# A change to a kernel

A Trainium2 kernel in raw Bass. Each change is traced through the code before it is run; then its result is given, and at the end why.

## The inputs

The reference program's inputs, by name, type and shape:

~~~text
x: float32 [6250, 128]
src: int32 [200000]
dst: int32 [200000]
L0_gnn_kernel: float32 [256, 128]
L0_gnn_bias: float32 [128]
L1_gnn_Wq: float32 [128, 128]
L1_gnn_bq: float32 [128]
L1_gnn_Wk: float32 [128, 128]
L1_gnn_bk: float32 [128]
L1_gnn_Wv: float32 [128, 128]
L1_gnn_bv: float32 [128]
L1_gnn_gamma: float32 [128]
L1_gnn_beta: float32 [128]
~~~

## The kernel

This version passes the check below. Parts that the changes do not touch are left out, as marked.

~~~python
from contextlib import ExitStack
import numpy as np
import concourse.bass as bass
from concourse import mybir
P = 128
FP32 = mybir.dt.float32
BF16 = mybir.dt.bfloat16
FP16 = mybir.dt.float16
I32 = mybir.dt.int32
ALU = mybir.AluOpType
ACT = mybir.ActivationFunctionType
AX = mybir.AxisListType
N_NODES = 6250
N_EDGES = 200000
D = 128
HEADS = 8
HEAD_DIM = D // HEADS
W = D + HEADS
BINS = -(-N_NODES // P)
NODE_SLOTS = BINS * P
LAST_NODES = N_NODES - (BINS - 1) * P
FULL = N_EDGES // P
TAIL = N_EDGES - FULL * P
COLS = FULL + 2
PAD_SRC = (1 << 14) - 1
T = 122
CHUNKS = -(-COLS // T)
BLK = 8
JS = 16
RB = 4
RANK_GROUPS = -(-BINS // RB)
PB = 6
OB = 42
ROWLEN = RB * T
BIG = 32768
tiles_of = lambda k: min(T, COLS - k * T)
pieces = lambda n, m: [(a, min(a + m, n)) for a in range(0, n, m)]
G = 3
slot_tiles = lambda k: -(-(min((k + 1) * T * P, N_EDGES) - k * T * P) // P)
cuts0 = lambda k: slot_tiles(k) + BINS - 1
groups0 = lambda k: -(-cuts0(k) // G)
members = lambda k, g: min(G, cuts0(k) - g * G)
INC = G * groups0(0) + 2
RING0 = 64
OHR = 6
GLOT = 4
GSEMS = 18
ROW = 3 * D + 2
W0 = D + 1
PAIRS = -(-BINS // 2)
LOT = 8
LOTS = -(-BINS // LOT)
TILES = (N_EDGES + BINS * (P - 1)) // P
RUN = T * P
CAPT = -(-(N_EDGES + RUN + P) // P)
LOCAL = P * P + RUN
RUN_LOT = 12
GROUPS = -(-TILES // G)
TT = 13
SLOT_TILES = TT * P
assert GROUPS * G <= SLOT_TILES and slot_tiles(0) + 1 <= P
assert SLOT_TILES - N_EDGES // P <= P
REGS = 24
RING1 = 8
NT = 4
NODE_STEPS = -(-BINS // NT)
class Count:
    def __init__(self, sem):
        self.sem, self.n = sem, 0
    def inc(self, ins, by=1):
        ins.then_inc(self.sem, by)
        self.n += by
        return self.n
def build(nc, x, src, dst, k0, b0, wq, bq, wk, bk, wv, bv, gamma, beta, out):
    def sb(name, shape, dt):
        return nc.sbuf_tensor(name, shape, dt).__enter__()
    def sbp(phase, name, shape, dt):
        return phase.enter_context(nc.sbuf_tensor(name, shape, dt))
    def sem(name):
        return nc.semaphore(name).__enter__()
# ... lines 81 to 88 stand in the diff
    kv_d = dram("kv_table", [NODE_SLOTS, 2 * D], FP32)
    bank = [nc.psum_tensor(f"bank{i}", [P, 512], FP32).__enter__() for i in range(8)]
    ident = sb("ident", [P, P], FP32)
    identb = sb("identb", [P, P], BF16)
    iota1 = sb("iota1", [P, P], FP32)
    stats = sb("stats", [P, BINS, 6], FP32)
    mv = sb("mv", [P, BINS, 2], FP32)
    rstd = sb("rstd", [P, BINS], FP32)
    nbias = sb("nbias", [P, BINS], FP32)
    k0_s = sb("k0_s", [P, 2, D], FP32)
    wn = sb("wn", [P, 3, D], FP32)
    wT = sb("wT", [P, 3, D], FP32)
    acc = sb("acc", [P, BINS, W], FP32)
    placed = ExitStack()
    vT = sbp(placed, "vT", [P, CHUNKS, P], FP32)
    nat_row = sbp(placed, "nat_row", [P, TT], I32)
    sorting = ExitStack()
    bin_b = sbp(sorting, "bin_b", [P, COLS], FP16)
    pcs = sbp(sorting, "pcs", [P, 2, COLS], FP16)
    lb = sbp(sorting, "lb", [P, CHUNKS, BINS + 1], FP32)
    ones_b = sbp(sorting, "ones_b", [P, P], FP16)
    earlier = sbp(sorting, "earlier", [P, P], FP16)
    rank_w = sbp(sorting, "rank_w", [P, P], FP16)
    sel = sbp(sorting, "sel", [2 * RANK_GROUPS, RANK_GROUPS, P], FP16)
    iota_b = sbp(sorting, "iota_b", [P, BINS, OB], FP16)
    iota_l = sbp(sorting, "iota_l", [P, P], FP16)
    tcol = sbp(sorting, "tcol", [P, 1], FP32)
    tcol_less = sbp(sorting, "tcol_less", [P, 1], FP32)
    tcol_b = sbp(sorting, "tcol_b", [P, 1], BF16)
    iota_i = sbp(sorting, "iota_i", [P, INC], FP32)
    iota_256 = sbp(sorting, "iota_256", [P, INC], FP32)
    bin_at = sbp(sorting, "bin_at", [P, BINS], FP32)
    tile_id = sbp(sorting, "tile_id", [P, TT], FP32)
    got = sbp(sorting, "got", [P, RING0, ROW], BF16)
    xs0 = got[:, :, :].rearrange("p a b -> p (a b)")[:, 0:2 * BINS * D].bitcast(FP32)\
        .rearrange("p (n f) -> p n f", f=D)
    s_zero = sem("s_zero")
    s_x = sem("s_x")
    quads = pieces(TT, 4)
    s_nat = [sem(f"s_nat{i}") for i in range(len(quads))]
    zeros = vT[:, :, :].rearrange("p a b -> p (a b)")
    zero_h = zeros[0:2 * RANK_GROUPS, 0:ROWLEN // 2].bitcast(FP16)
    with ExitStack() as phase:
        src_i = sbp(phase, "src_i", [P, COLS], I32)
        dst_e = sbp(phase, "dst_e", [P, COLS], I32)
        tmp_i = sbp(phase, "tmp_i", [P, COLS], I32)
        s_wl = sem("s_wl")
        s_pad = sem("s_pad")
        s_edge = sem("s_edge")
        s_zset = sem("s_zset")
        s_xpad = sem("s_xpad")
        with nc.Block() as block:
            c_pool = Count(sem("s_const"))
            @block.sync
            def _(sp):
                sp.wait_ge(s_pad, 2)
                with nc.allow_non_contiguous_dma("the last edges, one to a partition"):
                    for a, t in ((src, src_i), (dst, dst_e)):
                        sp.dma_start(t[:, 0:FULL], a[0:FULL * P].rearrange("(p c) -> p c", c=FULL))\
                          .then_inc(s_edge, 16)
                        sp.dma_start(t[0:TAIL, FULL:FULL + 1],
                                     a[FULL * P:N_EDGES].rearrange("(p c) -> p c", c=1)).then_inc(s_edge, 16)
                sp.wait_ge(s_xpad, 1)
                head = (BINS - 1) * P
                sp.dma_start(xs0[:, 0:BINS - 1, :],
                             x[0:head, :].rearrange("(n p) f -> p n f", p=P)).then_inc(s_x, 16)
                sp.dma_start(xs0[0:LAST_NODES, BINS - 1, :], x[head:N_NODES, :]).then_inc(s_x, 16)
            @block.scalar
            def _(a):
                for i, w in enumerate((wq, wk, wv)):
                    a.dma_start(wn[:, i, :], w).then_inc(s_wl, 16)
                a.dma_start(k0_s[:, :, :], k0.rearrange("(t p) f -> p t f", p=P)).then_inc(s_wl, 16)
                a.wait_ge(s_wl, 16 * 4)
            @block.gpsimd
            def _(g):
                iota = lambda t, **k: c_pool.inc(g.iota(t, allow_small_or_imprecise_dtypes=True, **k))
                iota(iota_b[:, :, :], pattern=[[1, BINS], [0, OB]], base=0, channel_multiplier=0)
                c_pool.inc(g.memset(earlier[:, :], 1.0))
                c_pool.inc(g.memset(ident[:, :], 0.0))
                c_pool.inc(g.memset(ones_b[:, :], 1.0))
                after(g, c_pool)
                c_pool.inc(g.affine_select(out=ident[:, :], in_=ident[:, :], compare_op=ALU.not_equal,
                                           fill=1.0, base=0, pattern=[[-1, P]], channel_multiplier=1))
                c_pool.inc(g.affine_select(out=earlier[:, :], in_=earlier[:, :], compare_op=ALU.is_gt, fill=0.0,
                                           base=0, pattern=[[1, P]], channel_multiplier=-1))
                g.memset(zeros, 0.0).then_inc(s_zset, 1)
# ... lines 175 to 205 left out
    with ExitStack() as phase:
        table = lambda name, shape, dt: sbp(phase, name, [P] + shape, dt)
        oh = table("oh", [2, BINS, T], FP16)
        cnt_b = table("cnt_b", [BINS], FP16)
        n_of = sbp(phase, "n_of", [BINS, 1], I32)
        nbc_i = sbp(phase, "nbc_i", [BINS, 2], I32)
        nbc = sbp(phase, "nbc", [BINS, 2], FP16)
        lbs = sbp(phase, "lbs", [BINS, CHUNKS], FP32)
        lbs_i = sbp(phase, "lbs_i", [BINS, 1], I32)
        lb2_i = sbp(phase, "lb2_i", [BINS, 2], I32)
# ... lines 216 to 218 left out
        base_i = sbp(phase, "base_i", [BINS, T], I32)
        hl_i = sbp(phase, "hl_i", [BINS, 2, T], I32)
        hl = sbp(phase, "hl", [BINS, 2, 2, T], FP16)
        rows = sbp(phase, "rows", [2 * RANK_GROUPS, 2, RB, T], FP16)
        posg = table("posg", [RANK_GROUPS, T], FP32)
        pos = table("pos", [T], FP32)
        pos_i = table("pos_i", [T], I32)
        dig_i = table("dig_i", [3, T], I32)
        dig = table("dig", [3, T], FP16)
        oh_j = table("oh_j", [JS, T], FP16)
        oh_w = table("oh_w", [BLK, T], FP16)
        pw = table("pw", [2, BLK, T], FP16)
# ... lines 231 to 234 left out
        v_i = table("v_i", [P], I32)
        dst0 = table("dst0", [2, P], I32)
        vt_i = table("vt_i", [P], I32)
        rT = table("rT", [P], BF16)
        te_i = table("te_i", [BINS - 1], I32)
        te = table("te", [BINS - 1], FP32)
        cmp = table("cmp", [2, BINS - 1], FP32)
        cuts = table("cuts", [2], FP32)
        lohi = table("lohi", [2], FP32)
        since = table("since", [INC], FP32)
        pick = table("pick", [INC], BF16)
        binT = table("binT", [BLK, JS], BF16)
        negx = table("negx", [2, INC], FP32)
        slot_f = sbp(phase, "slot_f", [1, INC], I32)
        slot_row = sbp(phase, "slot_row", [1, 2, INC], I32)
        bin0_row = sbp(phase, "bin0_row", [1, 2, INC], I32)
        away = table("away", [2, G, P], BF16)
        oh0 = table("oh0", [OHR, G, P], BF16)
        hn = table("hn", [2, 2, D], FP32)
        hT = table("hT", [2, 2, P], FP32)
        rest = table("rest", [4, 2, D], FP32)
        hk3 = table("hk3", [2 * LOT, ROW], BF16)
        reach = oh[:, :, :, :].rearrange("p a b t -> p (a b t)").bitcast(FP32)[:, 0:TT * BINS]\
            .rearrange("p (n m) -> p n m", m=BINS)
        cum = table("cum", [BINS], FP32)
        nb = table("nb", [BINS], FP32)
        run_row = sbp(phase, "run_row", [1, 2, 2, BINS], I32)
        end_row = sbp(phase, "end_row", [1, BINS], I32)
        tl_i = table("tl_i", [BINS], I32)
        tl = table("tl", [BINS], FP32)
        tend = table("tend", [BINS], FP32)
        step_b = table("step_b", [BINS], FP32)
        ones_t = table("ones_t", [BINS], FP32)
        bt_f = table("bt_f", [TT], FP32)
        bt_i = table("bt_i", [TT], I32)
        moved = table("moved", [TT], FP32)
        s_more = sem("s_more")
        s_num = sem("s_num")
        s_wT = sem("s_wT")
        s_wTr = sem("s_wTr")
        s_var0 = sem("s_var0")
        s_root0 = sem("s_root0")
        s_ln0 = sem("s_ln0")
        s_hn = sem("s_hn")
        s_tr0 = sem("s_tr0")
        s_hT0 = sem("s_hT0")
        s_hk = sem("s_hk")
        s_hi = sem("s_hi")
        s_rest = sem("s_rest")
        s_mid = sem("s_mid")
        s_lo = sem("s_lo")
        s_hkw = sem("s_hkw")
        s_oh = sem("s_oh")
        s_cnt = sem("s_cnt")
        s_cntb = sem("s_cntb")
        s_pre = sem("s_pre")
        s_nb = sem("s_nb")
        s_lb = sem("s_lb")
        s_lbr = sem("s_lbr")
        s_pread = sem("s_pread")
        s_base = sem("s_base")
        s_bw = [sem(f"s_bw{i}") for i in range(2)]
        s_row = [sem(f"s_row{i}") for i in range(2)]
        s_rank = sem("s_rank")
        s_rankr = sem("s_rankr")
        s_val = sem("s_val")
        s_plc = sem("s_plc")
        s_low = sem("s_low")
        s_v = sem("s_v")
        s_dst = sem("s_dst")
        s_vt = sem("s_vt")
        s_vTs = sem("s_vTs")
        s_inc = sem("s_inc")
        s_x0 = sem("s_x0")
        s_rows = sem("s_rows")
        s_away = sem("s_away")
        s_oh0 = sem("s_oh0")
        s_g = [sem(f"s_g{i}") for i in range(GSEMS)]
        s_m0 = sem("s_m0")
        s_a0 = sem("s_a0")
        s_btab = sem("s_btab")
        s_bw2 = sem("s_bw2")
        s_bof = sem("s_bof")
        s_bins = sem("s_bins")
# ... lines 319 to 325 stand in the diff
        steps = [(k, a, b) for k in range(CHUNKS) for a, b in pieces(tiles_of(k), PB)]
        step0 = [sum(len(pieces(tiles_of(i), PB)) for i in range(k)) for k in range(CHUNKS + 1)]
        bins_of = pieces(BINS, RB)
        share = lambda i, n: bins_of[i * RANK_GROUPS // n:(i + 1) * RANK_GROUPS // n] if i < n else []
        group0 = [sum(groups0(i) for i in range(k)) for k in range(CHUNKS + 1)]
        tile0 = [sum(slot_tiles(i) for i in range(k)) for k in range(CHUNKS + 1)]
        added = [sum(cuts0(i) for i in range(k)) + g * G for k in range(CHUNKS) for g in range(groups0(k))]
        lots_of = lambda k: pieces(slot_tiles(k), GLOT)
        lot0 = [sum(len(lots_of(i)) for i in range(k)) for k in range(CHUNKS + 1)]
        lot_size = [b - a for k in range(CHUNKS) for a, b in lots_of(k)]
        arrived = lambda n: 16 * sum(lot_size[n % GSEMS:n + 1:GSEMS])
        last_use = lambda k, t: group0[k] + min((t + BINS - 1) // G, groups0(k) - 1)
        def where(tile):
            k = max(i for i in range(CHUNKS) if tile0[i] <= tile)
            return k, tile - tile0[k]
        step_at = lambda g, n: [i for i in range(n) if 1 + 3 * i // 2 == g]
        stage_at = lambda n, j: 1 + 3 * n // 2 + 2 * j
        turn_groups = lambda k: max(groups0(k - 1) if k else 0,
                                    stage_at(len(pieces(tiles_of(k), PB)), 4) if k < CHUNKS else 0)
        nodes = lambda u: range(2 * u, min(2 * u + 2, BINS))
        first_ranks = [(4 + i, bins_of[a:b]) for i, (a, b) in enumerate(pieces(RANK_GROUPS, 3))]
        NEXT = 4 + len(first_ranks)
        assert NEXT + step0[1] >= PAIRS + 5
        with nc.Block() as block:
            @block.sync
            def _(sp):
                sp.wait_ge(s_zset, 1)
                for i in range(2):
# ... lines 354 to 369 stand in the diff
                    if k >= 2:
                        sp.wait_ge(s_row[k % 2], 16 * (k // 2))
                    sp.dma_start(base_d[k % 2, :, 0:BINS, 0:m].rearrange("l b t -> b l t"), hl[:, k % 2, :, 0:m])\
                      .then_inc(s_bw[k % 2], 16)
                    sp.wait_ge(s_bw[k % 2], 16 * (k // 2 + 1))
                    if k >= 2:
                        sp.wait_ge(s_rank, RANK_GROUPS * (k - 1))
                    sp.dma_start(rows[:, k % 2, :, :].rearrange("q b t -> q (b t)"),
                                 base_d[k % 2, :, :, :].rearrange("l (g b) t -> (l g) (b t)", b=RB))\
                      .then_inc(s_row[k % 2], 16)
                def numbers(row, top):
                    _, regs = nc.values_load_multi_w_load_instructions(
                        row, engines=[mybir.EngineType.SP], min_val=0, max_val=top,
                        skip_runtime_bounds_check_because="counts of at most N_EDGES edges, beside a bin's start")
                    return regs
                def append_runs(k):
# ... lines 386 to 399 stand in the diff
                        begin = numbers(run_row[0:1, k % 2, 0, a:b], RUN)
                        to = numbers(run_row[0:1, k % 2, 1, a:b], (BINS - 1) * CAPT * P + N_EDGES)
# ... lines 402 to 409 stand in the diff
                    if k + 2 < CHUNKS:
                        base_rows(k + 2)
                    append_runs(k)
                sp.wait_ge(s_ends, 1)
                sp.wait_ge(s_cp[(CHUNKS - 1) % 2], 16 * BINS * ((CHUNKS - 1) // 2 + 1))
                for a, b in pieces(BINS, 2 * RUN_LOT):
                    to = numbers(end_row[0:1, a:b], (BINS - 1) * CAPT * P + N_EDGES)
                    for i in range(b - a):
                        sp.dma_start(bins_d[bass.ds(to[i], P)], bins_d[BINS * CAPT * P:BINS * CAPT * P + P])\
                          .then_inc(s_end, 16)
                sp.wait_ge(s_btab, 1)
                with nc.allow_non_contiguous_dma("one tile's bin to a partition"):
                    sp.dma_start(bin_d.rearrange("(c p) -> p c", p=P), bt_i[:, :]).then_inc(s_bw2, 16)
                sp.wait_ge(s_bw2, 16)
            @block.gpsimd
            def _(g):
                c = Count(sem("s_gc"))
                iota = lambda t, **k: c.inc(g.iota(t, allow_small_or_imprecise_dtypes=True, **k))
                c.inc(g.memset(sel[:, :, :], 0.0))
                c.inc(g.memset(hk3[:, :, 3 * D:ROW], 0.0))
                iota(iota_i[:, :], pattern=[[1, INC]], base=0, channel_multiplier=0)
                iota(iota_256[:, :], pattern=[[256, INC]], base=0, channel_multiplier=0)
                after(g, c)
                c.inc(g.affine_select(out=sel[:, :, :], in_=sel[:, :, :], compare_op=ALU.not_equal,
                                      fill=128.0, base=0, pattern=[[-1, RANK_GROUPS], [0, P]],
                                      channel_multiplier=1))
                c.inc(g.memset(hk3[:, :, 3 * D:3 * D + 1], 1.0))
                after(g, c)
                c.inc(g.affine_select(out=sel[:, :, :], in_=sel[:, :, :], compare_op=ALU.not_equal,
                                      fill=1.0, base=-RANK_GROUPS, pattern=[[-1, RANK_GROUPS], [0, P]],
                                      channel_multiplier=1))
                c.inc(g.affine_select(out=rank_w[:, :], in_=earlier[:, :], compare_op=ALU.not_equal,
                                      fill=float(BIG), base=0, pattern=[[-1, P]], channel_multiplier=1))
                c.inc(g.tensor_copy(identb[:, :], ident[:, :]))
                c.inc(g.tensor_copy(tcol_b[:, :], tcol[:, :]))
                iota(bin_at[:, :], pattern=[[CAPT, BINS]], base=0, channel_multiplier=0)
                iota(tile_id[:, :], pattern=[[P, TT]], base=0, channel_multiplier=1)
                after(g, c)
                g.sem_inc(s_more, 1)
                hk_view = hk_d.rearrange("(n p) f -> p n f", p=P)
                for m in range(LOTS):
                    n0, n1 = m * LOT, min((m + 1) * LOT, BINS)
                    g.wait_ge(s_lo, -(-n1 // 2))
                    g.dma_start(hk_view[:, n0:n1, :], hk3[:, m % 2 * LOT:m % 2 * LOT + n1 - n0, :])\
                     .then_inc(s_hkw, 16)
                g.wait_ge(s_hkw, 16 * LOTS)
                for k in range(CHUNKS):
                    g.wait_ge(s_dst, k + 1)
                    for m, (a, b) in enumerate(lots_of(k)):
                        if tile0[k] + b - 1 >= RING0:
                            g.wait_ge(s_m0, last_use(*where(tile0[k] + b - 1 - RING0)) + 1)
                        for t in range(a, b):
                            g.indirect_dma_start(out=got[:, (tile0[k] + t) % RING0, :], out_offset=None, in_=hk_d,
                                                 in_offset=bass.IndirectOffsetOnAxis(dst0[:, k % 2, t:t + 1], 0))\
                             .then_inc(s_g[(lot0[k] + m) % GSEMS], 16)
                g.wait_ge(s_zero, 16 * 5)
                g.wait_ge(s_nrow, 1)
                g.wait_ge(s_end, 16 * BINS)
# ... lines 468 to 474 stand in the diff
            def _(v):
                c = Count(sem("s_v2"))
                iota_p = bank[3][:, 0:P]
                def one_hot(o, io, numbers):
                    n, m = o.shape[1], o.shape[2]
                    return v.tensor_tensor(out=o, in0=io[:, 0:n, 0:m],
                                           in1=numbers.unsqueeze(1).to_broadcast([P, n, m]), op=ALU.is_equal)
                def bins_one_hot(k, parts=range(3)):
                    lots = pieces(tiles_of(k), OB)
                    if k >= 2 and parts[0] == 0:
                        v.wait_ge(s_rank, RANK_GROUPS * (k - 1))
                    for j in parts:
                        if j < len(lots):
                            a, b = lots[j]
                            o, number = oh[:, k % 2, :, a:b], bin_b[:, k * T + a:k * T + b]
                            if k < 3:
                                ins = one_hot(o, iota_b, number)
                            else:
                                shape = [P, BINS, b - a]
                                ins = v.tensor_tensor(out=o, in0=iota_p[:, 0:BINS].unsqueeze(2).to_broadcast(shape),
                                                      in1=number.unsqueeze(1).to_broadcast(shape), op=ALU.is_equal)
                            if j == len(lots) - 1:
                                ins.then_inc(s_oh, 1)
                def block_counts(k):
                    m = tiles_of(k)
                    v.wait_ge(s_pre, k + 1)
                    c.inc(v.tensor_copy(n_of[:, :], bank[2][0:BINS, m:m + 1]))
                    after(v, c)
                    c.inc(v.tensor_scalar(out=nbc_i[:, 0:1], in0=n_of[:, :], scalar1=P - 1, scalar2=None,
                                          op0=ALU.bitwise_and))
                    c.inc(v.tensor_scalar(out=nbc_i[:, 1:2], in0=n_of[:, :], scalar1=P * P - P, scalar2=None,
                                          op0=ALU.bitwise_and))
                    after(v, c)
                    v.tensor_copy(nbc[:, :], nbc_i[:, :]).then_inc(s_nb, 1)
                def bases(k):
                    m = tiles_of(k)
                    v.wait_ge(s_lb, k + 1)
                    c.inc(v.tensor_copy(lb[:, k, :], bank[2][:, P:P + BINS + 1]))
                    v.tensor_copy(lbs[:, k:k + 1], bank[2][0:BINS, 192:193]).then_inc(s_lbr, 1)
                    v.wait_ge(s_lbr, k + 1)
                    v.tensor_scalar(out=base_i[:, 0:m], in0=bank[2][0:BINS, 0:m], scalar1=lbs[:, k:k + 1],
                                    scalar2=None, op0=ALU.add).then_inc(s_pread, 1)
                    v.wait_ge(s_pread, k + 1)
                    c.inc(v.tensor_scalar(out=hl_i[:, 0, 0:m], in0=base_i[:, 0:m], scalar1=7, scalar2=None,
                                          op0=ALU.arith_shift_right))
                    c.inc(v.tensor_scalar(out=hl_i[:, 1, 0:m], in0=base_i[:, 0:m], scalar1=P - 1, scalar2=None,
                                          op0=ALU.bitwise_and))
                    after(v, c)
                    if k >= 2:
                        v.wait_ge(s_bw[k % 2], 16 * (k // 2))
                    v.tensor_copy(hl[:, k % 2, :, 0:m], hl_i[:, :, 0:m]).then_inc(s_base, 1)
                def ranks(k, lot):
                    m = tiles_of(k)
                    for b0, b1 in lot:
                        r = RANK_GROUPS * k + b0 // RB
                        v.wait_ge(s_rank, r + 1)
                        if b0 == 0:
                            after(v, c)
                        v.tensor_reduce(out=posg[:, b0 // RB, 0:m],
                                        in_=bank[r % 2][:, 0:(b1 - b0) * m].rearrange("p (b t) -> p t b", t=m),
                                        axis=AX.X, op=ALU.max).then_inc(s_rankr, 1)
                def digits(k):
                    m = tiles_of(k)
                    v.wait_ge(s_rankr, RANK_GROUPS * (k + 1))
                    c.inc(v.tensor_reduce(out=pos[:, 0:m], in_=posg[:, :, 0:m].rearrange("p g t -> p t g"),
                                          axis=AX.X, op=ALU.max))
                    after(v, c)
                    if k:
                        v.wait_ge(s_val, 2 * step0[k])
                    c.inc(v.tensor_scalar(out=pos_i[:, 0:m], in0=pos[:, 0:m], scalar1=float(-BIG), scalar2=None,
                                          op0=ALU.add))
                    after(v, c)
                    c.inc(v.tensor_scalar(out=dig_i[:, 0, 0:m], in0=pos_i[:, 0:m], scalar1=7, scalar2=None,
                                          op0=ALU.arith_shift_right))
                    c.inc(v.tensor_scalar(out=dig_i[:, 1, 0:m], in0=pos_i[:, 0:m], scalar1=3, scalar2=JS - 1,
                                          op0=ALU.arith_shift_right, op1=ALU.bitwise_and))
                    c.inc(v.tensor_scalar(out=dig_i[:, 2, 0:m], in0=pos_i[:, 0:m], scalar1=BLK - 1, scalar2=None,
                                          op0=ALU.bitwise_and))
                    after(v, c)
                    c.inc(v.tensor_copy(dig[:, :, 0:m], dig_i[:, :, 0:m]))
# ... lines 555 to 559 left out
                    c.inc(v.tensor_tensor(
                        out=pw[:, :, :, 0:m], in0=oh_w[:, :, 0:m].unsqueeze(1).to_broadcast([P, 2, BLK, m]),
                        in1=pcs[:, :, k * T:k * T + m].unsqueeze(2).to_broadcast([P, 2, BLK, m]), op=ALU.mult))
                    after(v, c)
                def values(q):
# ... lines 565 to 567 left out
                    v.tensor_tensor(out=oh_t[:, q % 2, 0:b - a, :],
                                    in0=iota_p.unsqueeze(1).to_broadcast([P, b - a, P]),
                                    in1=dig[:, 0, a:b].unsqueeze(2).to_broadcast([P, b - a, P]),
                                    op=ALU.is_equal).then_inc(s_val, 1)
                    shape = [P, 2 * BLK, JS, b - a]
                    v.tensor_tensor(
                        out=val[:, q % 2, :, :, 0:b - a],
                        in0=pw[:, :, :, a:b].rearrange("p l w t -> p (l w) t").unsqueeze(2).to_broadcast(shape),
                        in1=oh_j[:, :, a:b].unsqueeze(1).to_broadcast(shape), op=ALU.mult).then_inc(s_val, 1)
# ... lines 577 to 643 left out
                def rows_of_slots(k):
# ... lines 645 to 648 left out
                    c.inc(v.tensor_copy(vt_i[:, :].rearrange("p (w j) -> p w j", j=JS),
                                        vT[:, k, :].rearrange("p (j w) -> p w j", w=BLK)))
# ... lines 651 to 702 left out
                def bin_tables():
# ... lines 704 to 718 left out
                    c.inc(v.tensor_scalar(out=step_b[:, :], in0=tl[:, :], scalar1=-1.0, scalar2=float(CAPT),
# ... lines 720 to 722 left out
                    c.inc(v.tensor_tensor(out=reach[:, :, :], in0=tile_id[:, :].unsqueeze(2).to_broadcast(shape),
                                          in1=tend[:, :].unsqueeze(1).to_broadcast(shape), op=ALU.is_ge))
# ... lines 725 to 728 left out
                    c.inc(v.tensor_tensor(out=reach[:, :, :], in0=reach[:, :, :],
                                          in1=step_b[:, :].unsqueeze(1).to_broadcast(shape), op=ALU.mult))
# ... lines 731 to 815 left out
            def _(t):
# ... lines 817 to 830 left out
                def block_bounds(k):
                    t.wait_ge(s_nb, k + 1)
                    for i in range(2):
                        t.matmul(bank[2][:, P:P + BINS + 1], nbc[:, i:i + 1].to_broadcast([BINS, P]),
# ... lines 835 to 900 left out
                        o = bank[5 + u % 3][:, i * W0:(i + 1) * W0]
                        s = bass.ds(regs[0][(i0 + i) % REGS], 1)
                        row = lambda a, b: got[:, s, a:b].rearrange("p a b -> p (a b)")
                        t.matmul(o, w, row(2 * D, 3 * D + 1), start=True, stop=False)
                        t.matmul(o[:, 0:D], w, row(D, 2 * D), start=False, stop=False)
                        ins = t.matmul(o[:, 0:D], w, row(0, D), start=False, stop=True)
                    ins.then_inc(s_m0, 1)
                def pair(u):
                    if u < PAIRS:
                        t.wait_ge(s_hn, u + 1)
                        if u >= 2:
                            t.wait_ge(s_hT0, u - 1)
                        for i in range(len(nodes(u))):
                            ins = t.transpose(bank[5 + u % 2 * 2][:, i * P:(i + 1) * P], hn[:, u % 2, i, :], ident[:, :])
                        ins.then_inc(s_tr0, 1)
                    if 0 <= u - 1 < PAIRS:
                        t.wait_ge(s_hT0, u)
                        t.wait_ge(s_hi, u - 1)
                        for i in range(len(nodes(u - 1))):
                            ins = t.matmul(bank[6][:, i * D:(i + 1) * D], hT[:, (u - 1) % 2, i, :], k0_s[:, 0, :],
                                           start=True, stop=True)
                        ins.then_inc(s_hk, 1)
                for i in range(3):
                    ins = t.transpose(bank[7][:, i * P:(i + 1) * P], wn[:, i, :], ident[:, :])
                ins.then_inc(s_wT, 1)
                counts(0)
                prefix(0)
                block_bounds(0)
                t.wait_ge(s_wTr, 1)
                for u in range(4):
                    pair(u)
                t.wait_ge(s_more, 1)
                for u, lot in first_ranks:
                    rank(0, lot)
                    pair(u)
                for i in range(step0[1]):
                    place(i)
                    pair(NEXT + i)
                turn(0)
                bins_of_slots(0)
                cut(0)
                counts(1)
                prefix(1)
                block_bounds(1)
                counts(2)
                prefix(2)
                block_bounds(2)
                rank(1, bins_of)
                for k in range(1, CHUNKS + 1):
                    n = len(pieces(tiles_of(k), PB)) if k < CHUNKS else 0
                    for g in range(turn_groups(k)):
                        if g < groups0(k - 1):
                            sums(k - 1, g)
                        for i in step_at(g, n):
                            place(step0[k] + i)
                            if i == 3 and k + 2 < CHUNKS:
                                counts(k + 2)
                            if i == 4 and k + 2 < CHUNKS:
                                prefix(k + 2)
                            if i == 6 and k + 2 < CHUNKS:
                                block_bounds(k + 2)
                            if k + 1 < CHUNKS:
                                rank(k + 1, share(i, n - 1))
                        if n and g == stage_at(n, 0):
                            bins_of_slots(k)
                        if n and g == stage_at(n, 1):
                            turn(k)
                        if n and g == stage_at(n, 2):
                            cut(k)
            @block.scalar
            def _(a):
                def counts_down(k):
                    m = tiles_of(k)
                    a.wait_ge(s_cnt, k + 1)
                    a.wait_ge(s_pre, k)
                    a.activation(cnt_b[0:m, :], bank[2][0:m, 0:BINS], ACT.Copy).then_inc(s_cntb, 1)
                def low_half(k):
                    a.wait_ge(s_plc, step0[k + 1])
                    a.wait_ge(s_v, k)
                    a.activation(low[:, :], bank[4][:, 0:P], ACT.Copy).then_inc(s_low, 1)
                def keep(k):
                    a.wait_ge(s_vt, k + 1)
                    if k == 0:
                        a.wait_ge(s_zero, 16 * 5)
                    a.activation(vT[:, k, :].rearrange("p (j w) -> p w j", w=BLK),
                                 bank[2][:, 256:256 + P].rearrange("p (w j) -> p w j", j=JS), ACT.Copy).then_inc(s_vTs, 1)
                def hot(k, g):
                    u = group0[k] + g
                    if g == 0:
                        a.wait_ge(s_rows, k + 1)
                    if u >= 2:
                        a.wait_ge(s_oh0, u - 1)
                    for i in range(members(k, g)):
                        n = g * G + i
                        ins = a.activation(away[:, u % 2, i, :], iota1[:, :], ACT.Abs, scale=1.0,
                                           bias=negx[:, k % 2, n:n + 1])
                    ins.then_inc(s_away, 1)
                    a.wait_ge(s_away, u + 1)
                    if u >= OHR:
                        a.wait_ge(s_m0, u - OHR + 1)
                    a.activation(oh0[:, u % OHR, :, :], away[:, u % 2, :, :], ACT.Relu, scale=-1.0, bias=1.0)\
                     .then_inc(s_oh0, 1)
                def pair(u):
                    if u < PAIRS:
                        if u >= 2:
                            a.wait_ge(s_tr0, u - 1)
                        for i, n in enumerate(nodes(u)):
                            ins = a.activation(hn[:, u % 2, i, :], xs0[:, n, :], ACT.Relu, scale=rstd[:, n:n + 1],
                                               bias=nbias[:, n:n + 1])
                        ins.then_inc(s_hn, 1)
                    if 0 <= u - 1 < PAIRS:
                        w = u - 1
                        m = len(nodes(w))
                        a.wait_ge(s_tr0, w + 1)
                        if w >= 2:
                            a.wait_ge(s_hk, w - 1)
                        a.activation(hT[:, w % 2, 0:m, :],
                                     bank[5 + w % 2 * 2][:, 0:m * P].rearrange("p (a b) -> p a b", b=P),
                                     ACT.Copy).then_inc(s_hT0, 1)
                    if 0 <= u - 2 < PAIRS:
                        w = u - 2
                        m = len(nodes(w))
                        hk = bank[6][:, 0:m * D].rearrange("p (a b) -> p a b", b=D)
                        a.wait_ge(s_hk, w + 1)
                        if 2 * w % LOT == 0 and 2 * w >= 2 * LOT:
                            a.wait_ge(s_hkw, 16 * (2 * w // LOT - 1))
                        a.activation(acc[:, 2 * w:2 * w + m, 0:D], hk, ACT.Copy, scale=2.0)
                        a.activation(hk3[:, 2 * w % (2 * LOT):2 * w % (2 * LOT) + m, 0:D], hk, ACT.Copy)\
                         .then_inc(s_hi, 1)
                    if 0 <= u - 4 < PAIRS:
                        w = u - 4
                        m = len(nodes(w))
                        a.wait_ge(s_rest, w + 1)
                        a.activation(hk3[:, 2 * w % (2 * LOT):2 * w % (2 * LOT) + m, D:2 * D],
                                     rest[:, w % 4, 0:m, :], ACT.Copy).then_inc(s_mid, 1)
                a.activation(bank[3][:, 0:P], iota_l[:, :], ACT.Copy).then_inc(s_num, 1)
                a.wait_ge(s_wT, 1)
                a.activation(wT[:, :, :], bank[7][:, 0:3 * P].rearrange("p (a b) -> p a b", b=P), ACT.Copy)\
                 .then_inc(s_wTr, 1)
                counts_down(0)
                a.wait_ge(s_var0, 1)
                a.activation(rstd[:, :], rstd[:, :], ACT.Sqrt).then_inc(s_root0, 1)
                a.wait_ge(s_ln0, 1)
                for u in range(NEXT + step0[1]):
                    pair(u)
                low_half(0)
                keep(0)
                counts_down(1)
                counts_down(2)
                for k in range(1, CHUNKS + 1):
                    n = len(pieces(tiles_of(k), PB)) if k < CHUNKS else 0
                    for g in range(turn_groups(k)):
                        if g < groups0(k - 1):
                            hot(k - 1, g)
                        for i in step_at(g, n):
                            if i == 4 and k + 2 < CHUNKS:
                                counts_down(k + 2)
                        if n and g == stage_at(n, 0):
                            low_half(k)
                        if n and g == stage_at(n, 1):
                            keep(k)
    sorting.close()
    xs = sb("xs", [P, BINS, D], FP32)
    hs = sb("hs", [P, BINS, D], FP32)
    b0_s = sb("b0_s", [P, D], FP32)
    bqkv = sb("bqkv", [P, 3, D], FP32)
    gam = sb("gam", [P, D], FP32)
    bet = sb("bet", [P, D], FP32)
    bin_row = sb("bin_row", [1, SLOT_TILES], I32)
# ... lines 1070 to 1073 left out
    with ExitStack() as phase:
# ... lines 1075 to 1101 left out
        with nc.Block() as block:
            @block.vector
            def _(v):
                c = Count(sem("s_v4"))
                def update(k):
# ... lines 1107 to 1117 left out
                    c.inc(v.tensor_tensor(out=upd[:, k % 2, 0:m, :], in0=upd[:, k % 2, 0:m, :],
                                          in1=b0_s[:, :].unsqueeze(1).to_broadcast([P, m, D]), op=ALU.add))
# ... lines 1120 to 1148 left out
                def plus_beta(k):
                    v.wait_ge(s_h1, k + 1)
                    c.inc(v.tensor_tensor(out=xs[:, cut(k), :], in0=xs[:, cut(k), :],
                                          in1=bet[:, :].unsqueeze(1).to_broadcast([P, nt(k), D]), op=ALU.add))
# ... lines 1153 to 1209 left out
            def _(a):
                for t, b in ((b0_s[:, :], b0), (bqkv[:, 0, :], bq), (bqkv[:, 1, :], bk), (bqkv[:, 2, :], bv),
                             (gam[:, :], gamma), (bet[:, :], beta)):
                    a.dma_start(t, b.rearrange("(a n) -> a n", a=1).to_broadcast([P, D])).then_inc(s_wl2, 16)
# ... lines 1214 to 1270 left out
    with ExitStack() as phase:
        nat = vT
        n_i = sbp(phase, "n_i", [P, 4 * P], I32)
        r_i = sbp(phase, "r_i", [P, 4 * P], I32)
        dst_i = sbp(phase, "dst_i", [P, SLOT_TILES], I32)
# ... lines 1276 to 1300 left out
        with nc.Block() as block:
            @block.gpsimd
            def _(g):
                for u in range(GROUPS):
# ... lines 1305 to 1308 left out
                    for i in range(G):
                        t = u * G + i
                        g.indirect_dma_start(out=kv[:, r, i, :], out_offset=None, in_=kv_d,
# ... lines 1312 to 1314 left out
            def _(v):
                c = Count(sem("s_v5"))
                def hot(u):
# ... lines 1318 to 1321 left out
                    v.tensor_tensor(out=oh1[:, u % 4, :, :],
                                    in0=bank[7][:, 0:P].unsqueeze(1).to_broadcast(shape),
                                    in1=r1[:, u * G:u * G + G].unsqueeze(2).to_broadcast(shape),
# ... lines 1325 to 1342 left out
                def weigh(u):
# ... lines 1344 to 1346 left out
                    v.tensor_tensor(out=by_head(wv_s[:, u % 2, :, 0:D]),
                                    in0=by_head(kv[:, u % RING1, :, D:2 * D]),
                                    in1=weight.unsqueeze(3).to_broadcast([P, G, HEADS, HEAD_DIM]),
# ... lines 1350 to 1487 left out
    with ExitStack() as phase:
# ... lines 1489 to 1496 left out
        with nc.Block() as block:
# ... lines 1498 to 1514 left out
            def _(v):
                c = Count(sem("s_v6"))
                def mean(k):
                    m = nt(k)
                    c.inc(v.tensor_tensor(out=by_head(o1[:, cut(k), :]), in0=by_head(acc[:, cut(k), 0:D]),
                                          in1=rw[:, cut(k), :].unsqueeze(3).to_broadcast([P, m, HEADS, HEAD_DIM]),
# ... lines 1521 to 1539 left out
                def finish(k):
                    v.wait_ge(s_z, k + 1)
                    c.inc(v.tensor_tensor(out=o1[:, cut(k), :], in0=o1[:, cut(k), :],
                                          in1=gam[:, :].unsqueeze(1).to_broadcast([P, nt(k), D]), op=ALU.mult))
# ... lines 1544 to 1579 left out
~~~

## The check

Each version is built for the chip and then run in the instruction-level simulator with its race detector on. The run must end, and the outputs must be finite and agree with the reference within bounds. A version can fail by a data race, a semaphore race, a deadlock, NaN or inf, wrong values, a read of memory that it has not written, or a refusal by the build. The simulator fills memory that was never written with NaN and refuses most reads of bytes that still belong to an earlier tile. The race detector takes semaphore waits and drains, with what follows from them, as order. Queue order serves between TensorE's matmuls and transposes, except in the row-tile case below; on another engine it does not order a compute instruction's write after an earlier compute instruction's read, whatever the distance. It also counts as data races, when nothing orders them, two engines on one PSUM bank and 32-partition quadrant, reads included; two matmuls from different row tiles of one tiling mode into one bank and quadrant; and two Pool instructions in which different Q7 cores both read or both write the same 16 partitions, the cores being counted from each operand's start partition. A wait on an engine's compute instruction covers its earlier compute instructions. Most reads of SBUF or PSUM bytes last written under another tensor's name are refused, padding included.

## Change 1, to the kernel above

~~~diff
--- before.py
+++ after.py
@@ -81,8 +81,8 @@
     def after(v, c, n=None):
         v.wait_ge(c.sem, c.n if n is None else n)
     dram = lambda name, shape, dt: nc.dram_tensor(name, shape, dt, kind="Internal").ap()
-    local_d = dram("sorted_chunk", [2, LOCAL], FP32)
-    bins_d = dram("slots_by_bin", [(BINS * CAPT + P) * P], FP32)
+    local_d = dram("sorted_chunk", [2, LOCAL], I32)
+    bins_d = dram("slots_by_bin", [(BINS * CAPT + P) * P], I32)
     base_d = dram("tile_bases", [2, 2, RANK_GROUPS * RB, T], FP16)
     bin_d = dram("bin_of_tile", [SLOT_TILES], I32)
     hk_d = dram("hk_table", [NODE_SLOTS, ROW], BF16)
@@ -319,7 +319,6 @@
         s_runs = sem("s_runs")
         s_loc = [sem(f"s_loc{i}") for i in range(2)]
         s_cp = [sem(f"s_cp{i}") for i in range(2)]
-        s_fill = [sem(f"s_fill{i}") for i in range(2)]
         s_ends = sem("s_ends")
         s_end = sem("s_end")
         s_nrow = sem("s_nrow")
@@ -354,16 +353,11 @@
                     sp.dma_start(base_d[i, :, :, :].rearrange("l (g b) t -> (l g) (b t)", b=RB), zero_h)\
                       .then_inc(s_zero, 16)
                 for i in range(2):
-                    sp.dma_start(local_d[i, P * P:LOCAL].rearrange("(p c) -> p c", c=P), zeros[0:T, 0:P])\
+                    sp.dma_start(local_d[i, P * P:LOCAL].rearrange("(p c) -> p c", c=P), zeros[0:T, 0:P].bitcast(I32))\
                       .then_inc(s_zero, 16)
                 slots_at = bins_d.rearrange("(r c) -> r c", c=P)
-                sp.dma_start(slots_at[BINS * CAPT:BINS * CAPT + P, :], zeros[:, 0:P]).then_inc(s_zero, 16)
+                sp.dma_start(slots_at[BINS * CAPT:BINS * CAPT + P, :], zeros[:, 0:P].bitcast(I32)).then_inc(s_zero, 16)
                 sp.wait_ge(s_zero, 16 * 5)
-                def fill(j):
-                    a, b = j * RUN, min((j + 1) * RUN, CAPT * P)
-                    sp.dma_start(bins_d[0:BINS * CAPT * P].rearrange("(b c) -> b c", b=BINS)[:, a:b],
-                                 local_d[0:1, P * P:P * P + b - a].to_broadcast([BINS, b - a]))\
-                      .then_inc(s_fill[j % 2], 16)
                 def base_rows(k):
                     m = tiles_of(k)
                     sp.wait_ge(s_base, k + 1)
@@ -386,14 +380,11 @@
                     sp.wait_ge(s_vTs, k + 1)
                     if k >= 2:
                         sp.wait_ge(s_cp[k % 2], 16 * BINS * (k // 2))
-                    sp.dma_start(local_d[k % 2, 0:P * P].rearrange("(p c) -> p c", c=P), vT[:, k, :])\
+                    sp.dma_start(local_d[k % 2, 0:P * P].rearrange("(p c) -> p c", c=P),
+                                 vT[:, k, :].bitcast(I32))\
                       .then_inc(s_loc[k % 2], 16)
                     sp.wait_ge(s_loc[k % 2], 16 * (k // 2 + 1))
                     sp.wait_ge(s_runs, k + 1)
-                    for j in (k, k + 1):
-                        sp.wait_ge(s_fill[j % 2], 16 * (j // 2 + 1))
-                    if (k + 2) * RUN < CAPT * P:
-                        fill(k + 2)
                     if k:
                         sp.wait_ge(s_cp[(k - 1) % 2], 16 * BINS * ((k - 1) // 2 + 1))
                     for a, b in pieces(BINS, RUN_LOT):
@@ -402,8 +393,6 @@
                         for i in range(b - a):
                             sp.dma_start(bins_d[bass.ds(to[i], RUN)], local_d[k % 2, bass.ds(begin[i], RUN)])\
                               .then_inc(s_cp[k % 2], 16)
-                fill(0)
-                fill(1)
                 base_rows(0)
                 base_rows(1)
                 for k in range(CHUNKS):
@@ -468,7 +457,8 @@
                 g.wait_ge(s_inc, CHUNKS)
                 for i, (a, b) in enumerate(quads):
                     for j in range(a, b):
-                        g.indirect_dma_start(out=vT[:, j, :], out_offset=None, in_=bins_d.rearrange("(r c) -> r c", c=P),
+                        g.indirect_dma_start(out=vT[:, j, :].bitcast(I32), out_offset=None,
+                                             in_=bins_d.rearrange("(r c) -> r c", c=P),
                                              in_offset=bass.IndirectOffsetOnAxis(nat_row[:, j:j + 1], 0))\
                          .then_inc(s_nat[i], 16)
             @block.vector
~~~

### Trace

1. Hunks in order.
 - `local_d` [2, LOCAL] and `bins_d` [(BINS*CAPT+P)*P] change from FP32 to I32, both 4 bytes.
 - The pair `s_fill` is removed.
 - The zero writes into `local_d` and the last P rows of `bins_d` gain `.bitcast(I32)` on the `zeros` source. `fill(j)`, which set every slot of each bin's region, is removed.
 - In `append_runs`, the `vT[:, k, :]` source gains a bitcast. The two `s_fill` waits and the `fill(k + 2)` call go.
 - The calls `fill(0)` and `fill(1)` go.
 - The final gather writes `vT[:, j, :].bitcast(I32)` from the I32 `bins_d`.

2. Constants. BINS = ceil(6250/128) = 49, FULL = 1562, TAIL = 64, COLS = 1564, CHUNKS = ceil(1564/122) = 13. RUN = 122*128 = 15616. CAPT = ceil((200000+15616+128)/128) = ceil(215744/128) = 1686, so a bin's region is 215808 elements. LOCAL = 16384+15616 = 32000. TT = 13, SLOT_TILES = 1664.

3. Does any DMA now have two dtypes? The Trainium skill's DMA page ties a cast to the GpSimd queue, so an SP copy of FP32 into I32 would be a fault.
 - `local_d[i, P * P:LOCAL]` is I32 from `zeros[0:T, 0:P].bitcast(I32)`, both [122, 128].
 - `slots_at[...]` is I32 from `zeros[:, 0:P].bitcast(I32)`, [128, 128].
 - `local_d[k % 2, 0:P * P]` is I32 from `vT[:, k, :].bitcast(I32)`, [128, 128].
 - The run copies are `bins_d` from `local_d`, I32 to I32. The end writes are `bins_d` to `bins_d`.
 - The gather is I32 on both sides.
 No printed use is left mixed. The bitcasts keep a 4-byte element and a unit last step, so shape and alignment stay. `vT` itself remains FP32, and its later readers find the same bits that FP32 copies would have carried.

4. Could the I32 form alter the numbers? `keep(k)` writes fp32 values into `vT[:, k, :]`, and the same 32 bits go to `local_d`, `bins_d` and back into `vT[:, j, :]`. Zero is the same pattern in both dtypes. No arithmetic instruction in the diff touches the I32 views.

5. Which slots of `bins_d` are now unwritten? Chunk k copies for each bin b
 `sp.dma_start(bins_d[bass.ds(to[i], RUN)], local_d[k % 2, bass.ds(begin[i], RUN)])`.
 Suppose bin b gets 320 edges from chunk 0. `to` is b*215808, and slots 0 to 15615 of the region are written. Chunk 1 starts at 320 and writes 320 to 15935. A middle chunk 6, starting near 1920, writes 1920 to 17535. Chunk 12, starting near 3900, writes 3900 to 19515. A chunk has at most 15616 edges, so the real ones always fit in one run, and the next start is never past the written part. Everything from 0 to the bin's count is therefore written, also if one bin takes all the edges. Slots well past the last run are unwritten.

6. Is each source run itself written? The declared bound of `begin` is RUN = 15616, so the end is at most 31232, below 32000. Elements 0 to 16383 come from the `vT` copy, waited by `s_loc`, and 16384 to 31999 from the zero write, waited by `sp.wait_ge(s_zero, 16 * 5)`. The increments number 2 base + 2 local + 1 bins = 5, so that count is still exact without `fill`.

7. Does the last partial tile of a bin read beyond its count into stale or unwritten slots? After the runs, `end_row` gives each bin's end, and
 `sp.dma_start(bins_d[bass.ds(to[i], P)], bins_d[BINS * CAPT * P:BINS * CAPT * P + P])`
 writes 128 zeros from the count on. For count 4082 the tiles are 32, slots 0 to 4095; the zeros cover 4082 to 4209. For a count of 128n+1 the tile reaches 127 slots past the count, still covered. The source, the first extra row, was zeroed under `s_zero`. The largest end, 48*215808+200000+128, stays inside the last region.

8. Which rows does the gather ask for? `step_b` is -tl + CAPT, and `reach` adds it for each bin with tile_id >= tend. Tile t of bin b gives row b*1686 + (t - first tile of b), within the rows of step 7. A tile past all bins gives 49*1686 + (t - total). With total at least 1563 and t at most 1663 the excess is at most 100, below the 128 rows zeroed at `BINS * CAPT`. The lines computing `tl` itself (704 to 718) are left out. The printed TILES bound, (N_EDGES + BINS*(P-1))//P, fits a ceiling per bin, and even one tile chosen as count//128 + 1 would read only slots that the 128 end zeros cover.

9. Is the unwritten remainder read some other way? The gather's `in_` view names all of `bins_d`, but the bytes moved are the rows in `nat_row`. A test for NaN over the whole FP32 view would have met the unwritten remainder; under I32 no value can be NaN. How far the simulator inspects an indirect source view is not printed, and the Trainium skill does not say. This remains the residual risk.

10. Which orders went with the `s_fill` waits?
 - Runs of chunk k against runs of k-1 in the same bin overlap in DRAM. `if k: sp.wait_ge(s_cp[(k - 1) % 2], 16 * BINS * ((k - 1) // 2 + 1))` stands. For k = 1 it waits 784 on `s_cp[0]`; for k = 12, 784*6 on `s_cp[1]`, chunks 1, 3, ..., 11.
 - Can `s_cp[0]` be filled by two chunks at once? Chunk 2's copies are issued after chunk 1's wait for all of chunk 0, so no.
 - Within a chunk the regions are apart: the furthest write, 200000 + 15616 = 215616, is below 215808.
 - Reuse of `local_d[k % 2]` at k = 2 waits 784 on `s_cp[0]`, as before. Its zero part has no later writer.
 - `fill` also read `local_d[0]` past P*P, a read with no writer to protect.

11. End writes against the final runs: `s_cp[0]` is awaited at 784*7 for chunks 0, 2, ..., 12, and chunk 11 was awaited before chunk 12 was issued. The Trainium skill's DMA page says that only the full completion count shows that data landed, and each of these is the full count. The gather waits for `s_end` at 16*49 = 784, which is issued after all that, so every write to `bins_d` is ordered before it. The zero rows follow from `s_zero`.

12. Does the gather's overwrite of `vT[:, j, :]` gain a hazard? The SP reads of `vT` are covered by `s_loc`, awaited before the chunks' copies and hence before `s_end`. The vector reads stay behind `s_inc` at 13. `keep(0)` still waits `s_zero` at 80 before overwriting the zero source.

13. Could a leftover use of `s_fill` or `fill` refuse the build? Definition, waits and all calls are removed together, and no printed line names them. Freed SP time starts chunks earlier, but `s_vTs`, `s_runs`, `s_base` and `s_row` still gate them by count.

14. Weighing. The riskiest new access is the gather from a `bins_d` that is no longer filled throughout. It is closed by the overlapping RUN copies, by the 128 zeros written at each bin's end and awaited with `g.wait_ge(s_end, 16 * BINS)`, and by the zeroed rows past BINS*CAPT. Orders and dtypes hold on the printed lines. A small doubt stays over the treatment of the whole source view and the unseen lines. The forecast is a pass.

Verdict before the run: it passes the check (chance of passing: 88 in 100).

### Result

The version passed the check. It also gave the right result on a Trainium2 chip.

## Why change 1 passed

A near version read memory that it had not written, or went out of bounds:

~~~text
RuntimeError: Attempt to read data for DRAM tensor sorted_chunk accessed memory that's partially uninitialized
~~~

From that version to this one:

~~~diff
--- before.py
+++ after.py
@@ -353,7 +353,10 @@
                     sp.dma_start(base_d[i, :, :, :].rearrange("l (g b) t -> (l g) (b t)", b=RB), zero_h)\
                       .then_inc(s_zero, 16)
+                for i in range(2):
+                    sp.dma_start(local_d[i, P * P:LOCAL].rearrange("(p c) -> p c", c=P), zeros[0:T, 0:P].bitcast(I32))\
+                      .then_inc(s_zero, 16)
                 slots_at = bins_d.rearrange("(r c) -> r c", c=P)
                 sp.dma_start(slots_at[BINS * CAPT:BINS * CAPT + P, :], zeros[:, 0:P].bitcast(I32)).then_inc(s_zero, 16)
-                sp.wait_ge(s_zero, 16 * 3)
+                sp.wait_ge(s_zero, 16 * 5)
                 def base_rows(k):
                     m = tiles_of(k)
@@ -449,5 +452,5 @@
                                                  in_offset=bass.IndirectOffsetOnAxis(dst0[:, k % 2, t:t + 1], 0))\
                              .then_inc(s_g[(lot0[k] + m) % GSEMS], 16)
-                g.wait_ge(s_zero, 16 * 3)
+                g.wait_ge(s_zero, 16 * 5)
                 g.wait_ge(s_nrow, 1)
                 g.wait_ge(s_end, 16 * BINS)
@@ -969,5 +972,5 @@
                     a.wait_ge(s_vt, k + 1)
                     if k == 0:
-                        a.wait_ge(s_zero, 16 * 3)
+                        a.wait_ge(s_zero, 16 * 5)
                     a.activation(vT[:, k, :].rearrange("p (j w) -> p w j", w=BLK),
                                  bank[2][:, 256:256 + P].rearrange("p (w j) -> p w j", j=JS), ACT.Copy).then_inc(s_vTs, 1)
~~~

Without `fill`, most of each bin's region in `bins_d` is never written. Only two kinds of write remain before the gather. Each run copy puts RUN = 15616 elements at `to[i]`, and the next starts where the real entries so far end. The end writes then put P = 128 zeros from each bin's count, which covers its last partial tile. Tiles past all bins fall in the 128 rows at `BINS * CAPT`, zeroed from `zeros[:, 0:P].bitcast(I32)`. The gather waits `g.wait_ge(s_end, 16 * BINS)`.

The run copies must themselves read written bytes. `local_d[k % 2, 0:P * P]` receives only 16384 elements, while `bass.ds(begin[i], RUN)` may end as far as 15616 + 15616 = 31232. The zero write to `local_d[i, P * P:LOCAL]`, awaited by `sp.wait_ge(s_zero, 16 * 5)`, supplies 16384 to 31999. The near version lacked that write and counted to 3. Its message names `sorted_chunk`, partially uninitialized; the reader is likely a run copy whose `begin` exceeds 768. The rule, that unwritten memory may not be read, comes from the check and this message. The table's I32 type did not hide the gap. The version passed the simulator and gave the right result on a chip.

The trace in hindsight. The forecast was right. Steps 5 to 8 decided it, and step 6 closed the near version's fault: an end of at most 31232 below 32000, with five increments of `s_zero`. Step 14 ranked the gather as the riskiest access; the near run broke at `sorted_chunk`, which step 6 had covered. Step 8 rested partly on left-out lines for `tl`. Step 9 left open how the indirect source view is treated; the pass settles that the partly unwritten `bins_d` is accepted in this gather. The message also shows that an I32 table is still checked for unwritten bytes.

To carry over. When a change removes a prefill of a DRAM table, bound each fixed-length copy's source and each later gathered row, and name the write and the full-count wait that cover its padding.
